# A change to a kernel

A Trainium2 kernel in Tile. Each change is traced through the code before it is run; then its result is given, and at the end why.

## The inputs

The reference program's inputs, by name, type and shape:

~~~text
x: float32 [128, 64, 256]
adj: float32 [64, 64]
L0_gnn_Wg0: float32 [256, 256]
L0_gnn_bg0: float32 [256]
L0_gnn_Wg1: float32 [256, 256]
L0_gnn_bg1: float32 [256]
L0_gnn_Wih: float32 [4, 1024, 256]
L0_gnn_Whh: float32 [4, 1024, 256]
L0_gnn_bih: float32 [4, 1024]
L0_gnn_bhh: float32 [4, 1024]
L1_gnn_W1: float32 [512, 256]
L1_gnn_b1: float32 [512]
L1_gnn_g1: float32 [512]
L1_gnn_be1: float32 [512]
L1_gnn_W2: float32 [256, 512]
L1_gnn_b2: float32 [256]
L1_gnn_g2: float32 [256]
L1_gnn_be2: float32 [256]
L2_gnn_W_lin: float32 [256, 256]
L2_gnn_W_val: float32 [256, 256]
L2_gnn_a: float32 [4, 64]
L2_gnn_W_out: float32 [256, 256]
L2_gnn_src: int32 [512]
L2_gnn_dst: int32 [512]
L3_gnn_W1: float32 [256, 128]
L3_gnn_b1: float32 [128]
L3_gnn_W2: float32 [128, 256]
L3_gnn_b2: float32 [256]
~~~

## The kernel

This version passes the check below. Parts that the changes do not touch are left out, as marked.

~~~python
from contextlib import ExitStack
import concourse.bass as bass
import concourse.tile as tile
from concourse import mybir
from concourse._compat import with_exitstack
F32 = mybir.dt.float32
I32 = mybir.dt.int32
AF = mybir.ActivationFunctionType
ALU = mybir.AluOpType
AX = mybir.AxisListType
PSUM = bass.MemoryType.PSUM
N = 64
NB = 128
D = 256
P = 128
E = 512
NT = NB * N // P
EPS = 2.0 ** -24
SAFMIN = 2.0 ** -126
BIG = 1.0e4
LEAF = 16
QL_FIRST = 32
QL_CHUNK = 16
QL_ROUNDS = 28
SWEEPS = 30
def sweep_start(s):
    return max(0, (s - 4) // 2)
def _const_blocks():
# ... lines 29 to 48 left out
    out["start"] = np.broadcast_to(np.array([[sweep_start(s) for s in range(SWEEPS)]]), (N, SWEEPS))
    out["half"] = p % 32 // LEAF == np.arange(2)[None, :]
    out["onezero"] = np.broadcast_to(np.array([[1, 0]]), (N, 2))
    out["k4a"] = np.broadcast_to(np.array([[0, 1, 1, 0]]), (N, 4))
    out["k4c"] = np.broadcast_to(np.array([[1, 0, 0, 1]]), (N, 4))
    return {k: np.ascontiguousarray(v, np.float32) for k, v in out.items()}
def const_array():
    import numpy as np
    blocks = _const_blocks()
    at, pos = 0, {}
    for k, v in blocks.items():
        pos[k] = (at, v.shape[1])
        at += v.shape[1]
    return np.concatenate(list(blocks.values()), axis=1), pos
CONST_POS = const_array()[1]
CONST_COLS = sum(w for _, w in CONST_POS.values())
def u(ap):
    return ap.bitcast(I32)
class Eigh:
    def __init__(self, tc, keep, tmp, psum, consts, ident, ones):
        self.tc, self.nc = tc, tc.nc
        self.keep, self.tmp, self.psum = keep, tmp, psum
        self.ident, self.ones = ident[:N, :N], ones[:N, :N]
        self.consts = consts
        self.bank = "eps"
        self.junk = keep.tile([N, N], F32, tag="junk", name="junk")
    def c(self, name):
        at, w = CONST_POS[name]
        return self.consts[:, at : at + w]
    def t(self, tag, w=1, bufs=None):
        return self.tmp.tile([N, w], F32, tag=tag, name=tag, bufs=bufs)
    def ps(self, w=N, rows=N):
        return self.psum.tile([P, 512], F32, tag=self.bank, name=self.bank)[:rows, :w]
    def tt(self, o, a, b, op):
        self.nc.vector.tensor_tensor(o, a, b, op)
    def mul(self, o, a, b):
        self.tt(o, a, b, ALU.mult)
    def ts(self, o, a, s1, op0, s2=None, op1=ALU.bypass):
        if s2 is None:
            self.nc.vector.tensor_scalar(o, a, s1, None, op0)
        else:
            self.nc.vector.tensor_scalar(o, a, s1, s2, op0, op1)
    def stt(self, o, a, s, b, op0, op1):
        self.nc.vector.scalar_tensor_tensor(o, a, s, b, op0, op1)
    def dot(self, acc, a, b):
        w = a.free_size()
        self.nc.vector.tensor_tensor_reduce(
            out=self.junk[:, :w], in0=a, in1=b, scale=1.0, scalar=0.0,
            op0=ALU.mult, op1=ALU.add, accum_out=acc,
        )
    def put(self, o, mask, data):
        self.nc.vector.copy_predicated(o, u(mask), data)
    def copy(self, o, a):
        self.nc.vector.tensor_copy(o, a)
    def recip(self, o, a):
        self.nc.vector.reciprocal(o, a)
    def mm(self, o, lhsT, rhs):
        self.nc.tensor.matmul(o, lhsT, rhs, start=True, stop=True)
    def twice_sqrt(self, o, h):
        w = h.free_size()
        s, r = self.t("sq_s", w), self.t("sq_r", w)
        self.nc.scalar.activation(s, h, AF.Sqrt)
        self.recip(r, s)
        if w == 1:
            self.stt(o, h, r, s, ALU.mult, ALU.add)
        else:
            self.mul(r, h, r)
            self.tt(o, r, s, ALU.add)
    def abs(self, o, a):
        self.stt(o, a, -1.0, a, ALU.mult, ALU.max)
    def half_sign(self, o, a):
        self.ts(o, a, 0.0, ALU.is_ge, 0.5, ALU.subtract)
    def rows_of(self, o, col, n):
        dg, ps = self.t("dg", N), self.ps(n)
        self.ts(dg[:, :n], self.c(f"diag{n}"), col, ALU.mult)
        self.mm(ps, self.c(f"same{n}"), dg[:, :n])
        self.copy(o, ps)
    def blocks(self, o, x, n, masks):
        for g in range(N // n):
            self.ts(o[:, g * n : (g + 1) * n], x, masks[:, g : g + 1], ALU.mult)
    def transposed(self, o, x):
        ps = self.ps()
        self.nc.tensor.transpose(ps, x, self.ident)
        self.copy(o, ps)
# ... lines 133 to 168 left out
    def ql_first(self, d, e, neg, l):
        L = LEAF
# ... lines 171 to 181 left out
    def ql_step(self, d, e, Z, flip, neg):
        L = LEAF
        iota = self.c("iota")[:, :L]
        T = self.t
# ... lines 186 to 304 left out
        cc, ct, same, one = (T(k) for k in ("vcc", "vct", "vsame", "vone"))
# ... lines 306 to 350 left out
    def leaf_ql(self, d, e, Z, flip):
        tc, nc = self.tc, self.nc
        neg = self.keep.tile([N, LEAF], F32, tag="neg", name="neg")
        left = self.keep.tile([1, 1], I32, tag="left", name="left")
        def unfinished(at_most):
            l, ps = self.t("l"), self.ps(1, 1)
            self.ql_first(d, e, neg, l)
            self.ts(l, l, 50.0, ALU.is_lt)
            self.mm(ps, self.ones[:, 0:1], l)
            self.nc.vector.tensor_scalar(left, ps, 0.5, float(at_most), ALU.is_gt, ALU.mult)
            return nc.values_load(left[0:1, 0:1], min_val=0, max_val=at_most)
# ... lines 362 to 368 left out
    def merge(self, n, Qbd, dcol, erow, Qout, lam):
# ... lines 370 to 399 left out
        QT = T("mQT", N)
# ... lines 401 to 502 left out
        def below(o, at):
            self.ts(den, dd, at, ALU.subtract)
            self.recip(den, den)
            self.dot(sm, den, zk)
            self.ts(o, sm, rho, ALU.mult, -1.0, ALU.is_lt)
# ... lines 508 to 532 left out
        DT = T("DT", N)[:, :n]
# ... lines 534 to 570 left out
        S = T("S", N)[:, :n]
# ... lines 572 to 578 left out
    def block_transpose(self, o, x, n):
        if n == 32:
            self.nc.vector.transpose(o, x)
        else:
            self.transposed(o, x)
    def products(self, QT, Q64, U, UT):
        self.copy(QT[:, 1, :], QT[:, 0, :])
        self.copy(Q64[:, 1, :], Q64[:, 0, :])
        for o, a, b in ((U, QT, Q64), (UT, Q64, QT)):
            ps = self.ps(N, P)
            self.mm(ps, a.rearrange("p k i -> p (k i)"), b[:, 0, :])
            self.copy(o, ps)
    def from_leaves(self, d16, e16, Z, flip, e, QT, U, UT):
        k = self.keep
        self.leaf_ql(d16, e16, Z, flip)
        bd = k.tile([N, N], F32, tag="gqbd", name="gqbd")
        Q32 = k.tile([N, 32], F32, tag="gq32", name="gq32")
        Q64 = k.tile([N, 2, N], F32, tag="gq64", name="gq64")
        dcol, lam, lam2 = (k.tile([N, 1], F32, tag=t, name=t) for t in ("gdcol", "glam", "glam2"))
# ... lines 598 to 603 left out
class FastEigh(Eigh):
# ... lines 605 to 618 left out
    def qt(self, tag, shape):
        return self.ql.tile([N] + shape, F32, tag=tag, name=tag)
    def twice_sqrt(self, o, h):
        y = self.t("ts_y", h.free_size())
        self.rsqrt(y, h)
        self.stt(o, h, 2.0, y, ALU.mult, ALU.mult)
    def tridiagonal(self, A0, QT, e, dcol):
        gt, idn = self.c("gt"), self.ident
        H = self.keep.tile([N, N], F32, tag="Hh", name="Hh")
        self.copy(H, idn)
        T = self.keep.tile([N, 3 * N], F32, tag="AQR", name="AQR")
        A, R = T[:, :N], T[:, 2 * N :]
# ... lines 631 to 675 left out
    def leaf_ql_fast(self, d16, e16, flip, Z, bad):
        L, T, v = LEAF, self.t, self.nc.vector
        keep = lambda tag, shape: self.keep.tile([N] + shape, F32, tag=tag, name=tag)
        big = self.qt
        DE = keep("DE", [3, L])
        D, DF, E2 = (DE[:, k, :] for k in range(3))
        self.keep_d = D
        CS = big("CS", [2, SWEEPS, L])
        GA = big("GA", [SWEEPS, L])
        GE = big("GE", [SWEEPS, L])
        NG = big("NG", [SWEEPS + 1, L])
        LA = keep("LA", [SWEEPS + 1])
# ... lines 688 to 695 left out
        def first(s):
            dd, ab, act = T("qdd", L), T("qab", L), T("qact", L)
            self.mul(dd[:, : L - 1], D[:, : L - 1], D[:, 1:])
            self.stt(ab[:, : L - 1], dd[:, : L - 1], -1.0, dd[:, : L - 1], ALU.mult, ALU.max)
            self.ts(ab[:, : L - 1], ab[:, : L - 1], -EPS * EPS, ALU.mult, -SAFMIN, ALU.add)
            self.tt(NG[:, s, : L - 1], E2[:, : L - 1], ab[:, : L - 1], ALU.is_ge)
            self.stt(act[:, : L - 1], NG[:, s, : L - 1], 100.0, iox, ALU.mult, ALU.add)
            v.tensor_reduce(LA[:, s : s + 1], act[:, : L - 1], AX.X, ALU.min)
        for s in range(SWEEPS):
# ... lines 705 to 725 left out
            G, C = GA[:, s, :], CS[:, 0, s, :]
# ... lines 727 to 730 left out
            X_, R_ = RP, En
# ... lines 732 to 742 left out
            S = CS[:, 1, s, :]
# ... lines 744 to 773 left out
        SG = big("qSG", [SWEEPS + 1, L])
        Q = big("qQ", [SWEEPS, L])
        one = big("qone", [SWEEPS, L])
# ... lines 777 to 791 left out
        S = CS[:, 1, :, : L - 1]
# ... lines 793 to 816 left out
    def rotate(self, z, c, s, k):
        a, b = (self.t(t, LEAF)[:, : 2 * k].rearrange("p (k j) -> p k j", j=2) for t in ("za", "zb"))
        z = z.rearrange("p (k j) -> p k j", j=2)
        self.tt(a, z, c[:, :, None].to_broadcast([N, k, 2]), ALU.mult)
        self.tt(b, z, s[:, :, None].to_broadcast([N, k, 2]), ALU.mult)
        self.tt(z[:, :, 1], a[:, :, 1], b[:, :, 0], ALU.add)
        self.tt(z[:, :, 0], a[:, :, 0], b[:, :, 1], ALU.subtract)
    def last_pair(self, D, el, flip, l2):
        T, L = self.t, LEAF
# ... lines 826 to 850 left out
        cc, ct, same, one = (T(k) for k in ("vcc", "vct", "vsame", "vone"))
# ... lines 852 to 873 left out
        self.put(x1, flip, r2)
        self.copy(x2, r2)
        self.put(x2, flip, r1)
        self.put(dl, l2, x1)
        self.put(dn, l2, x2)
        o = T("vo", 2)
        self.copy(o, self.c("onezero"))
        self.put(o, l2.to_broadcast([N, 2]), v2)
        return o
    def merge_fast(self, n, Qbd, dcol, erow, Qout, lam, bad):
        T, v = self.t, self.nc.vector
        diag, same, grp = self.c(f"diag{n}"), self.c(f"same{n}"), self.c(f"grp{n}")
        W = lambda tag, bufs=None: T(tag, N, bufs=bufs)[:, :n]
        rho, sg = T("rho"), T("sg")
        for g in range(N // n):
            k = g * n + n // 2 - 1
            if g == 0:
                self.ts(rho, erow[:, k : k + 1], grp[:, g : g + 1], ALU.mult)
            else:
                self.stt(rho, erow[:, k : k + 1], grp[:, g : g + 1], rho, ALU.mult, ALU.add)
        self.half_sign(sg, rho)
        self.ts(sg, sg, 2.0, ALU.mult)
        self.abs(rho, rho)
        self.ts(rho, rho, 2.0, ALU.mult)
        dg, sel, sb = W("dg"), T("sel", N), T("selb", N)
        self.ts(dg, diag, dcol, ALU.mult)
        self.ts(sb, self.c(f"bot{n}"), sg, ALU.mult)
        self.tt(sel, sb, self.c(f"top{n}"), ALU.add)
        ps = self.ps(2 * N).rearrange("p (k i) -> p k i", k=2)[:, :, :n]
        self.mm(ps[:, 0, :], same, dg)
        self.mm(ps[:, 1, :], sel, Qbd[:, :n])
        dz = T("dz", 2 * N, bufs=1).rearrange("p (k i) -> p k i", k=2)[:, :, :n]
        self.copy(dz[:, 0, :], ps[:, 0, :])
        self.ts(dz[:, 1, :], ps[:, 1, :], 2.0 ** -0.5, ALU.mult)
        yield
        dr, zr = dz[:, 0, :], dz[:, 1, :]
        tol, mx, small, keep, zk, z2 = T("tol"), T("mm1"), W("small"), W("keep", 1), W("zk", 1), W("zsq")
        v.tensor_reduce(mx, dz, AX.XY, ALU.max, apply_absolute_value=True)
        self.ts(tol, mx, 8.0 * EPS, ALU.mult)
        self.abs(small, zr)
        self.ts(small, small, rho, ALU.mult, tol, ALU.is_le)
        self.ts(keep, small, -1.0, ALU.mult, 1.0, ALU.add)
        self.mul(z2, zr, zr)
        self.mul(zk, z2, keep)
        kc, zc, sz, nk, zc2 = T("kc", bufs=1), T("zc", bufs=1), T("sz"), T("nk"), T("zc2")
        self.dot(kc, keep, diag)
        self.dot(zc, zr, diag)
        v.tensor_reduce(sz, zk, AX.X, ALU.add)
        v.tensor_reduce(nk, keep, AX.X, ALU.add)
        both, off, d0 = W("both", 1), W("off", 1), W("d0m", 1)
        self.ts(both, keep, kc, ALU.mult)
        self.tt(off, both, diag, ALU.is_gt)
        self.ts(d0, dr, dcol, ALU.subtract)
        yield
        lhs, rhs = W("lhs"), W("rhs")
        self.mul(zc2, zc, zc)
        self.stt(lhs, d0, zc, zr, ALU.mult, ALU.mult)
        self.abs(lhs, lhs)
        self.ts(rhs, z2, zc2, ALU.add, tol, ALU.mult)
        self.tt(lhs, rhs, lhs, ALU.is_ge)
        self.mul(lhs, lhs, off)
        v.tensor_reduce(mx, lhs, AX.X, ALU.max)
        self.tt(bad, bad, mx, ALU.max)
        self.ts(mx, nk, 1.5, ALU.is_lt)
        self.tt(bad, bad, mx, ALU.max)
        cand, nxt, has, gap, gn = W("candm"), T("nxt"), T("has"), T("gap"), T("gn")
        self.stt(cand, dr, dcol, small, ALU.is_le, ALU.max)
        self.stt(cand, cand, BIG, dr, ALU.mult, ALU.add)
        v.tensor_reduce(nxt, cand, AX.X, ALU.min)
        self.ts(has, nxt, BIG / 2, ALU.is_lt)
        self.mul(gap, sz, rho)
        self.tt(gn, nxt, dcol, ALU.subtract)
        self.put(gap, has, gn)
        self.ts(zk, zk, rho, ALU.mult)
        yield
        dd, df, den = W("ddm", 1), W("dfm"), W("den")
        v.memset(dd, BIG)
        self.put(dd, both, d0)
        mid, lo, hi, org, sm, ng, right = (T(k, bufs=1) for k in ("mid", "lo", "hw", "org", "smr", "ng", "right"))
        def below(o, at, than):
            self.ts(den, dd, at, ALU.subtract)
            self.recip(den, den)
            self.dot(sm, den, zk)
            self.tt(o, sm, than, ALU.is_lt)
        sn, ns = T("sn"), T("ns")
        v.memset(ns, -1.0)
        self.ts(mid, gap, 0.5, ALU.mult)
        below(ng, mid, ns)
        self.tt(right, ng, has, ALU.mult)
        self.mul(right, right, kc)
        self.copy(org, dcol)
        self.put(org, right, nxt)
        self.ts(df, dr, org, ALU.subtract)
        self.copy(hi, gap)
        self.put(hi, has, mid)
        self.ts(sn, right, -2.0, ALU.mult, 1.0, ALU.add)
        self.ts(ns, sn, -1.0, ALU.mult)
        self.ts(df, df, sn, ALU.mult)
        self.put(dd, both, df)
        v.memset(lo, 0.0)
        yield 2
        for bit in range(30, -1, -1):
            self.ts(u(mid), u(lo), 1 << bit, ALU.bitwise_or)
            below(ng, mid, ns)
            self.stt(ng, mid, hi, ng, ALU.is_le, ALU.mult)
            self.put(lo, ng, mid)
            if bit % 2 == 0:
                yield 4.2
        self.ts(lo, lo, 1e-30, ALU.max, sn, ALU.mult)
        self.ts(df, dr, org, ALU.subtract)
        self.put(dd, both, df)
        delta = W("delta", 1)
        self.ts(delta, dd, lo, ALU.subtract)
        self.copy(lam, dcol)
        self.tt(mid, org, lo, ALU.add)
        self.put(lam, kc, mid)
        DT, num, dn = W("DT"), W("num"), W("dnm")
        self.block_transpose(DT, delta, n)
        yield
        v.memset(num, 1.0)
        self.put(num, both, DT)
        self.ts(dn, diag, -2.0, ALU.mult, 1.0, ALU.add)
        self.ts(d0, d0, -1.0, ALU.mult)
        self.put(dn, off, d0)
        self.recip(dn, dn)
        self.mul(num, num, dn)
        w = n
        while w > 1:
            w //= 2
            self.mul(num[:, :w], num[:, :w], num[:, w : 2 * w])
        zh = T("zh")
        self.ts(num[:, 0:1], num[:, 0:1], 1e-30, ALU.max)
        self.twice_sqrt(zh, num[:, 0:1])
        self.half_sign(zc, zc)
        self.mul(zh, zh, zc)
        self.ts(dg, diag, zh, ALU.mult)
        ps = self.ps(n)
        self.mm(ps, same, dg)
        V, nn, rn, nkc = W("V", 1), T("nn"), T("rn"), T("nkc")
        self.recip(V, delta)
        self.mul(V, V, ps)
        yield
        self.mul(V, V, both)
        self.dot(nn, V, V)
        self.ts(nn, nn, 1e-30, ALU.max)
        self.rsqrt(rn, nn)
        self.ts(V, V, rn, ALU.mult)
        self.ts(nkc, kc, -1.0, ALU.mult, 1.0, ALU.add)
        self.stt(V, diag, nkc, V, ALU.mult, ALU.add)
        S, bd, bt = W("S"), T("bd", N), T("bt", N)
        self.block_transpose(S, V, n)
        self.blocks(bd, Qbd[:, :n], n, grp)
        self.transposed(bt, bd)
        yield
        ps = self.ps(n)
        self.mm(ps, bt, S)
        self.copy(Qout, ps)
    def steps(self, A, U, UT):
        k = self.keep
        kt = lambda tag, shape: k.tile([N] + shape, F32, tag=tag, name=tag)
        QT, e, dcol = kt("QT", [2, N]), kt("e", [N]), kt("dcol", [1])
        d16, e16, Z0, flip = kt("d16", [LEAF]), kt("e16", [LEAF]), kt("Z0", [LEAF]), kt("flip", [1])
        bad = kt("bad", [1])
        self.state = d16, e16, Z0, flip, e, QT
        self.bad = bad
        self.nc.vector.memset(e, 0.0)
        yield from self.tridiagonal(A, QT[:, 0, :], e, dcol)
        self.leaves(dcol, e, d16, e16, Z0, flip)
        yield
        Z = kt("Z", [LEAF])
        self.copy(Z, Z0)
        yield from self.leaf_ql_fast(d16, e16, flip, Z, bad)
        self.ql_done = True
        bd, Q32, Q64 = kt("qbd", [N]), kt("q32", [32]), kt("q64", [2, N])
        lam, lam2 = kt("lam", [1]), kt("lam2", [1])
        for g in range(2):
            self.ts(bd[:, g * LEAF : (g + 1) * LEAF], Z, self.c("half")[:, g : g + 1], ALU.mult)
        self.dot(dcol, self.keep_d, self.c("d16"))
        yield
        yield from self.merge_fast(32, bd, dcol, e, Q32, lam, bad)
        self.blocks(bd, Q32, 32, self.c("grp32"))
        yield
        yield from self.merge_fast(64, bd, lam, e, Q64[:, 0, :], lam2, bad)
        self.products(QT, Q64, U, UT)
def inv_sqrt(nc, pool, o, h, eps=0.0):
    s = pool.tile(list(h.shape), F32, tag="is_s", name="is_s")
    r = pool.tile(list(h.shape), F32, tag="is_r", name="is_r")
    if eps:
        t = pool.tile(list(h.shape), F32, tag="is_t", name="is_t")
        nc.vector.tensor_scalar(t, h, eps, None, ALU.add)
        h = t
    nc.scalar.activation(s, h, AF.Sqrt, scale=0.25)
    nc.vector.reciprocal(r, s)
    nc.vector.tensor_tensor(r, r, h, ALU.mult)
    nc.vector.scalar_tensor_tensor(r, r, 0.25, s, ALU.mult, ALU.add)
    nc.vector.reciprocal(o, r)
class Norm:
    def __init__(self, nc, pool, X, n, act=False):
        self.nc, self.pool, self.X, self.n, self.act = nc, pool, X, n, act
        self.todo = []
    def add(self, t, src, n=1):
        nc = self.nc
        if not self.todo:
            self.mv = self.pool.tile([P, self.n, 2], F32, tag="ln_mv", name="ln_mv")
        x = self.X[:, t : t + n, :].rearrange("p n d -> p (n d)")
        nc.vector.tensor_tensor(x, src, x, ALU.add)
        for k in range(t, t + n):
            st = self.pool.tile([P, 6], F32, tag="ln_st", name="ln_st")
            nc.vector.bn_stats(st, self.X[:, k, :])
            nc.vector.bn_aggr(self.mv[:, len(self.todo), :], st)
            self.todo.append(k)
        if len(self.todo) == self.n:
            self.flush()
    def flush(self):
        nc, n = self.nc, len(self.todo)
        rs = self.pool.tile([P, self.n], F32, tag="ln_rs", name="ln_rs")
        inv_sqrt(nc, self.pool, rs[:, :n], self.mv[:, :n, 1], 1e-5)
        if self.act:
            sh = self.pool.tile([P, self.n], F32, tag="ln_sh", name="ln_sh")
            nc.vector.scalar_tensor_tensor(sh[:, :n], self.mv[:, :n, 0], -1.0, rs[:, :n], ALU.mult, ALU.mult)
        for k, t in enumerate(self.todo):
            x = self.X[:, t, :]
            if self.act:
                nc.scalar.activation(x, x, AF.Identity, bias=sh[:, k : k + 1], scale=rs[:, k : k + 1])
                continue
            nc.vector.tensor_scalar(x, x, self.mv[:, k, 0:1], rs[:, k : k + 1], ALU.subtract, ALU.mult)
        self.todo = []
@with_exitstack
def tile_adj_resnorm(ctx: ExitStack, tc: tile.TileContext, I: dict, out: bass.AP, layers: int = 4):
    nc = tc.nc
    v, s, te = nc.vector, nc.scalar, nc.tensor
    const = ctx.enter_context(tc.tile_pool(name="const", bufs=1))
    def load(name, shape, src, eng=nc.sync, dtype=F32):
        t = const.tile(shape, dtype, tag=name, name=name)
        eng.dma_start(t, src)
        return t
    bda = const.tile([P, P], F32, tag="bda", name="bda")
    v.memset(bda, 0.0)
    for b in range(2):
        (nc.sync, s)[b].dma_start(bda[b * N : (b + 1) * N, b * N : (b + 1) * N], I["adjT"])
    kio = lambda w: w.rearrange("(k p) f -> p k f", p=P)
    beyond, head = ExitStack(), ExitStack()
    ho = beyond.enter_context(tc.tile_pool(name="ho", bufs=1, side="right"))
    hn = beyond.enter_context(tc.tile_pool(name="hn", bufs=2, side="right"))
    lh = head.enter_context(tc.tile_pool(name="lh", bufs=1, side="right"))
    b0c = lh.tile([P, 2], F32, tag="b0c", name="b0c")
    s.dma_start(b0c, I["bg0"].rearrange("o (c p) -> p (o c)", p=P))
    wg0 = lh.tile([P, 2, D], F32, tag="wg0", name="wg0")
    nc.sync.dma_start(wg0, kio(I["Wg0"]))
    X = const.tile([P, NT, D], F32, tag="X", name="X")
    xt = I["x"].rearrange("(t b) n d -> (b n) t d", b=2)
    nc.sync.dma_start(X[:, :4, :], xt[:, :4, :])
    ident = load("ident", [P, P], I["ident"], s)
    adj = load("adj", [N, N], I["adj"], s)
    wg1 = lh.tile([P, 2, D], F32, tag="wg1", name="wg1")
    nc.sync.dma_start(wg1, kio(I["Wg1"]))
    b2c = lh.tile([P, D], F32, tag="b2c", name="b2c")
    s.dma_start(b2c, I["bg1"].partition_broadcast(P).rearrange("p o d -> p (o d)"))
    bl = lh.tile([P, 4, 8], F32, tag="bl", name="bl")
    bh = lh.tile([P, 4, 8], F32, tag="bh", name="bh")
    s.dma_start(bl, I["bih"])
    s.dma_start(bh, I["bhh"])
    cst = load("cst", [N, CONST_COLS], I["consts"], nc.gpsimd)
    ones = const.tile([P, P], F32, tag="ones", name="ones")
    v.memset(ones, 1.0)
    EDGE = (("GG", E), ("lg", E), ("kp", E + 1), ("br", E + 1), ("ix", 4))
    WE = sum(w for _, w in EDGE)
    dram = ctx.enter_context(tc.tile_pool(name="dram", bufs=1, space=bass.MemoryType.DRAM))
    edge_d = dram.tile([P, WE], F32, tag="edge_d", name="edge_d")
    attn_d = dram.tile([N * N + E, 2 * P], F32, tag="attn_d", name="attn_d")
    def edge_tables(t):
        at, o = 0, {}
        for name, w in EDGE:
            o[name] = t[:, at : at + w]
            at += w
        return [o[k] for k in ("GG", "lg", "kp", "br")] + [o["ix"].bitcast(I32)]
    bdah = const.tile([P, P], F32, tag="bdah", name="bdah")
    bdu, bdut = bda, bdah
    ek = ctx.enter_context(tc.tile_pool(name="ek", bufs=1))
    et = ctx.enter_context(tc.tile_pool(name="et", bufs=1))
    own = ExitStack()
    eps = own.enter_context(tc.tile_pool(name="eps", bufs=1, space=PSUM))
    def col(tag):
        return ek.tile([P, 1], F32, tag=tag, name=tag)
    def psum(rows, w):
        return eps.tile([P, 512], F32, tag="eps", name="eps")[:rows, :w]
    A = ek.tile([N, N], F32, tag="A", name="A")
    def degrees():
        with tc.tile_pool(name="e0", bufs=1) as e0:
            cs_, deg, dg, jk = col("cs_"), col("deg"), col("dg"), e0.tile([P, P], F32, tag="jk", name="jk")
            v.tensor_reduce(cs_, bda, AX.X, ALU.add)
            ps = psum(P, 1)
            te.matmul(ps, bda, ones[:, 0:1], start=True, stop=True)
            v.tensor_tensor(deg, ps, cs_, ALU.add)
            v.tensor_tensor(jk, bda, ident, ALU.mult)
            v.tensor_reduce(dg, jk, AX.X, ALU.add)
            v.tensor_tensor(deg, deg, dg, ALU.subtract)
            deg1, dinv, dv = col("deg1"), col("dinv"), e0.tile([P, P], F32, tag="dv_", name="dv_")
            v.tensor_scalar(deg1, deg, 1.0, None, ALU.add)
            inv_sqrt(nc, et, dinv, deg1)
            v.tensor_scalar(dv, ident, dinv, None, ALU.mult)
            ps = psum(P, P)
            te.matmul(ps, ones, dv, start=True, stop=True)
            v.tensor_tensor(jk, bda, ident, ALU.add)
            v.scalar_tensor_tensor(bdah, jk, dinv, ps, ALU.mult, ALU.mult)
            dpos = col("dpos")
            v.tensor_scalar(dpos, deg, 0.0, None, ALU.is_gt)
            v.tensor_scalar(deg1, deg, 1e-30, None, ALU.max)
            inv_sqrt(nc, et, dinv, deg1)
            v.tensor_tensor(dinv, dinv, dpos, ALU.mult)
            v.tensor_scalar(dv, ident, dinv, None, ALU.mult)
            dr = psum(N, N)
            te.matmul(dr, ones[:N, :N], dv[:N, :N], start=True, stop=True)
            v.tensor_tensor(A, adj, bda[:N, :N], ALU.add)
            v.tensor_scalar(jk[:N, :N], ident[:N, :N], deg[:N], None, ALU.mult)
            v.scalar_tensor_tensor(A, A, -0.5, jk[:N, :N], ALU.mult, ALU.add)
            v.scalar_tensor_tensor(A, A, dinv[:N], dr, ALU.mult, ALU.mult)
    U = ek.tile([P, N], F32, tag="U", name="U")
    UT = ek.tile([P, N], F32, tag="UT", name="UT")
    fast = FastEigh(tc, ek, et, eps, cst, ident, ones)
    pieces = fast.steps(A, U, UT) if layers > 3 else iter(())
    owed, seen = [0.0], [0]
    mark = [v.memset(ek.tile([1, 1], F32, tag="mark", name="mark"), 0.0).ins]
    fast.ql_done = layers < 4
    PACE = 1.9
    def pump(n):
        owed[0] += n
        body = nc.cur_bb.bb.instructions
        for i in reversed(body[seen[0] :]):
            if i.engine == mark[0].engine:
                mark[0] = i
                break
        with tc.issue_after(mark[0]):
            while owed[0] > 0:
                owed[0] -= next(pieces, None) or 2.6
        seen[0] = len(body)
    def sort_edges(gk, gp):
        def gt_(tag, shape, dtype=F32, bufs=None):
            return gk.tile(shape, dtype, tag=tag, name=tag, bufs=bufs)
        edge_s = gt_("edge_s", [P, WE])
        GG, lg, kp, br, ix = edge_tables(edge_s)
        pmod = gt_("pmod", [P, 1])
        s.dma_start(pmod, I["pmod"])
        ei, ef = gt_("PM", [P, 2, E], I32), gt_("ef", [P, 2, E])
        for k, name in enumerate(("src", "dst")):
            nc.gpsimd.dma_start(ei[:, k, :], I[name].partition_broadcast(P))
        v.tensor_copy(ef, ei)
        ec, ecf = gt_("ec", [P, 2, 4], I32), gt_("ecf", [P, 2, 4])
        for k, name in enumerate(("src", "dst")):
            nc.gpsimd.dma_start(ec[:, k, :], I[name].rearrange("(k p) -> p k", p=P))
        v.tensor_copy(ecf, ec)
        it, itf = gt_("row0", [P, E], I32), gt_("itf", [P, E])
        nc.gpsimd.iota(it, pattern=[[1, E]], base=0, channel_multiplier=0)
        v.tensor_copy(itf, it)
        ic, icf = gt_("ic", [P, 4], I32), gt_("icf", [P, 4])
        nc.gpsimd.iota(ic, pattern=[[P, 4]], base=0, channel_multiplier=1)
        v.tensor_copy(icf, ic)
        kr, kc, cmp, rank = gt_("kr", [P, E]), gt_("kc", [P, 4]), gt_("cmp_", [P, E]), gt_("rank_", [P, 4])
        for k, e_, i_ in ((kr, ef, itf), (kc, ecf, icf)):
            v.scalar_tensor_tensor(k, e_[:, 0, :], float(N), e_[:, 1, :], ALU.mult, ALU.add)
            v.scalar_tensor_tensor(k, k, float(E), i_, ALU.mult, ALU.add)
        PM = gt_("PM", [P, 4, E])
        for k in range(4):
            v.tensor_scalar(cmp, kr, kc[:, k : k + 1], None, ALU.is_lt)
            v.tensor_reduce(rank[:, k : k + 1], cmp, AX.X, ALU.add)
            v.tensor_scalar(PM[:, k, :], itf, rank[:, k : k + 1], None, ALU.is_equal)
        row = [gt_(k, [P, E]) for k in ("row0", "itf")]
        for w in range(2):
            ps = gp.tile([P, 512], F32, tag="ps", name="ps")
            for k in range(4):
                lb = gt_("lb", [P, P], bufs=2)
                v.tensor_scalar(lb, ones, ecf[:, w, k : k + 1], None, ALU.mult)
                te.matmul(ps, lb, PM[:, k, :], start=(k == 0), stop=(k == 3))
            v.tensor_copy(row[w], ps)
        wk = gt_("PM", [P, 4, E])
        key, kd, cnt, last = (wk[:, k, :] for k in range(4))
        v.scalar_tensor_tensor(key, row[1], float(N), row[0], ALU.mult, ALU.add)
        v.memset(kd[:, 0:1], 0.0)
        v.tensor_tensor(kd[:, 1:], key[:, 1:], key[:, : E - 1], ALU.is_equal)
        v.memset(last, 1.0)
        v.tensor_tensor_scan(cnt, kd, last, 0.0, ALU.mult, ALU.add)
        v.tensor_scalar(last[:, : E - 1], kd[:, 1:], -1.0, 1.0, ALU.mult, ALU.add)
        sc_ = gt_("sc_", [P, 4, 2])
        ps = gp.tile([P, 512], F32, tag="ps", name="ps")
        for k in range(4):
            for w, o in enumerate((key, last)):
                te.matmul(ps[:, 2 * k + w : 2 * k + w + 1], o[:, k * P : (k + 1) * P], ident[:, 0:1], start=True, stop=True)
        v.tensor_copy(sc_.rearrange("p k w -> p (k w)"), ps[:, :8])
        v.tensor_scalar(icf, icf, float(N * N), None, ALU.add)
        v.tensor_tensor(kc, sc_[:, :, 0], icf, ALU.subtract)
        v.tensor_tensor(kc, kc, sc_[:, :, 1], ALU.mult)
        v.tensor_tensor(kc, kc, icf, ALU.add)
        v.tensor_copy(ix, kc)
        v.memset(kp, 0.0)
        v.tensor_tensor(kp[:, 1:E], row[0][:, 1:], row[0][:, : E - 1], ALU.is_equal)
        v.tensor_scalar(br, kp, 1.0, 1e30, ALU.subtract, ALU.mult)
        OS, OD = gt_("kr", [P, E]), gt_("ef", [P, E])
        v.tensor_scalar(OS, row[0], pmod, None, ALU.is_equal)
        v.tensor_scalar(OD, row[1], pmod, None, ALU.is_equal)
        v.tensor_tensor(GG, OS, OD, ALU.add)
        ps = gp.tile([P, 512], F32, tag="ps", name="ps")
        te.matmul(ps[:N, :], adj, OS[:N, :], start=True, stop=True)
        pick = gt_("cmp_", [P, E])[:N]
        v.tensor_tensor(pick, ps[:N, :], OD[:N, :], ALU.mult)
        ps = gp.tile([P, 512], F32, tag="ps", name="ps")
        te.matmul(ps, ones[:N, :], pick, start=True, stop=True)
        v.scalar_tensor_tensor(OD, ps, 1e-8, cnt, ALU.add, ALU.mult)
        s.activation(lg, OD, AF.Ln)
        v.tensor_tensor(lg, lg, last, ALU.mult)
        v.tensor_scalar(last, last, 1.0, 1e30, ALU.subtract, ALU.mult)
        v.tensor_tensor(lg, lg, last, ALU.add)
        nc.sync.dma_start(edge_d, edge_s)
    fast.ql = head.enter_context(tc.tile_pool(name="eq", bufs=1, side="right"))
    with tc.tile_pool(name="lw", bufs=1) as lw, tc.tile_pool(
        name="l0c", bufs=1
    ) as lc, tc.tile_pool(name="l0p", bufs=2, space=PSUM) as pp, tc.tile_pool(
        name="l0r", bufs=1, space=PSUM
    ) as pr, tc.tile_pool(name="l0q", bufs=4, space=PSUM) as pq:
        G = 4 * D
        TG = 16
        W = TG * P
        def load_x(g):
            for q in range(g == 0, TG // 4):
                t0 = g * TG + q * 4
                nc.sync.dma_start(X[:, t0 : t0 + 4, :], xt[:, t0 : t0 + 4, :])
        def weights(p):
            wi = lw.tile([P, 2, G], F32, tag="wi", name="wi", bufs=2)
            nc.sync.dma_start(wi, kio(I["WihT"][p - 1]))
            wh = None
            if p > 1:
                wh = lw.tile([P, 2, G], F32, tag="wh", name="wh")
                nc.sync.dma_start(wh, kio(I["WhhT"][p - 1]))
            return wi, wh
        load_x(0)
        v.tensor_tensor(bl, bl, bh, ALU.add)
        negc = lw.tile([P, 2, N], F32, tag="negc", name="negc")
        b0w = lc.tile([P, 2, 512], F32, tag="h1", name="b0w")[:, :, :P]
        rs = lw.tile([P, 1], F32, tag="rs", name="rs")
        ps = pp.tile([P, 512], F32, tag="ps", name="ps")
# ... lines 1313 to 1316 left out
        ps = pp.tile([P, 512], F32, tag="ps", name="ps")
        te.matmul(ps[:, :1], bda, ones[:, 0:1], start=True, stop=True)
        v.tensor_copy(rs, ps[:, :1])
        ps = pp.tile([P, 512], F32, tag="ps", name="ps")
        for c in range(2):
            te.matmul(ps[:, :D], b0w[:, c, :], wg1[:, c, :], start=(c == 0), stop=(c == 1))
        v.scalar_tensor_tensor(b2c, ps[:, :D], rs, b2c, ALU.mult, ALU.add)
        ln = Norm(nc, hn, X, 8)
        def convolve(g, H):
            for q in range(TG // 4):
                axT = lc.tile([P, 2, 512], F32, tag="ay", name="axT")
                for k in range(2):
                    ps = pp.tile([P, 512], F32, tag="ps", name="ps")
# ... lines 1330 to 1334 left out
                h1 = lc.tile([P, 2, 512], F32, tag="h1", name="h1")
                for c in range(2):
                    ps = pp.tile([P, 512], F32, tag="ps", name="ps")
# ... lines 1338 to 1343 left out
                y2 = lc.tile([P, 4, D], F32, tag="ay", name="y2")
                for j in range(0, 4, 2):
                    ps = pp.tile([P, 512], F32, tag="ps", name="ps")
# ... lines 1347 to 1353 left out
                for c in range(2):
                    ps = pp.tile([P, 512], F32, tag="ps", name="ps")
# ... lines 1356 to 1361 left out
        def windows(l0, H, p, w, side):
# ... lines 1363 to 1367 left out
            for b0, b1, n0, n1 in parts:
                M = (b1 - b0) * (n1 - n0) * TG
                at = lambda c, k: hn[:, c, b0:b1, n0 * p + k : (n1 - 1) * p + k + 1 : p, :]
                cst_ = l0.tile([P, 2, 512], F32, tag="lc", name="lc", bufs=2)
                hst = None
                for k in range(p):
                    hnew = l0.tile([P, 2, 512], F32, tag="lh", name="lh", bufs=2) if k < p - 1 else None
                    gates, left = {}, 8 if k else 6
                    for gt in (0, 1, 3, 2):
                        if gt == 1 and k == 0:
                            continue
                        gates[gt] = l0.tile([P, 2, 512], F32, tag="gate", name="gate", bufs=5)
                        for c in range(2):
                            left -= 1
                            o = gt * 2 + c
                            ps = pq.tile([P, 512], F32, tag="pq", name="pq")[:, :M]
# ... lines 1384 to 1412 left out
        def residual(g, H, pool, tag):
            hj = H.rearrange("p c (m j) -> p c j m", j=TG)
            for j in range(0, TG, 2):
                ps = pool.tile([P, 512], F32, tag=tag, name=tag)
                for i in range(2):
                    for c in range(2):
                        te.transpose(ps[:, i * D + c * P : i * D + (c + 1) * P], hj[:, c, j + i, :], ident)
                ln.add(g * TG + j, ps, 2)
                yield
        def paced(steps, n, over):
            have = [0.0]
            def go(w):
                have[0] += w * n / over
                while have[0] >= 1:
                    have[0] -= 1
                    next(steps, None)
            return go
        new_h = lambda g: (ho if g % 2 else lc).tile([P, 2, W], F32, tag="H", name="H")
        H = new_h(0)
# ... lines 1432 to 1435 left out
        with tc.tile_pool(name="gk", bufs=1) as gk:
            sort_edges(gk, pp)
        LOAD = {p: (TG * 2 * (N // p) / 512) * (6 + 16 * (p - 1)) for p in range(1, 5)}
        with tc.tile_pool(name="l0g", bufs=1) as l0:
            back = iter(())
            for g in range(NT // TG):
# ... lines 1442 to 1447 left out
                if g < NT // TG - 1:
                    if g < NT // TG - 2:
                        load_x(g + 2)
                    H = new_h(g + 1)
# ... lines 1452 to 1462 left out
    def finish():
        nc.sync.dma_start(out.rearrange("(t b) n d -> (b n) t d", b=2), X)
    keep1, only1 = ExitStack(), ExitStack()
    own1 = lambda where, **k: where.enter_context(tc.tile_pool(reuse_waits="tile", **k))
    ly = own1(keep1, name="l1y", bufs=1)
    own2 = lambda where, **k: own1(where, side="right", **k)
    dram = keep1.enter_context(tc.tile_pool(name="l1d", bufs=1, space=bass.MemoryType.DRAM))
    lw, sm = own2(only1, name="l1w", bufs=1), own2(only1, name="l1s", bufs=2)
    pp = own1(only1, name="l1p", bufs=7, space=PSUM)
    def lload(name, shape, src, eng=nc.sync):
        t = lw.tile(shape, F32, tag=name, name=name)
        eng.dma_start(t, src)
        return t
    NQ = NT // 4
    Y = [ly.tile([P, 2, 512], F32, tag=f"Y{q}", name="Y") for q in range(NQ)]
# ... lines 1478 to 1481 left out
    st1 = lw.tile([P, 4, NQ, 6], F32, tag="st1", name="st1")
    st2 = lw.tile([P, 2, NQ, 6], F32, tag="st2", name="st2")
    xd = [dram.tile([P, 4, D], F32, tag=f"xd{q}", name=f"xd{q}") for q in range(NQ)]
    def affine(tag, st, vec, n):
        mv = sm.tile([P, n, 2], F32, tag=tag + "mv", name=tag + "mv")
        for c in range(n):
            v.bn_aggr(mv[:, c, :], st[:, c].rearrange("p q k -> p (q k)"))
        sc = ly.tile([P, n], F32, tag=tag + "sc", name=tag + "sc")
        sh = ly.tile([P, n], F32, tag=tag + "sh", name=tag + "sh")
        t = sm.tile([P, n], F32, tag=tag + "t", name=tag + "t")
        v.tensor_scalar(t, mv[:, :, 1], 1e-5, None, ALU.add)
        inv_sqrt(nc, sm, sc, t)
        v.tensor_tensor(sc, sc, vec[:, 1, :], ALU.mult)
        v.tensor_tensor(t, mv[:, :, 0], vec[:, 0, :], ALU.add)
        v.tensor_tensor(t, vec[:, 0, :], t, ALU.subtract)
        v.tensor_tensor(t, t, sc, ALU.mult)
        v.tensor_tensor(sh, t, vec[:, 2, :], ALU.add)
        return sc, sh
    def xq(q):
        return X[:, q * 4 : q * 4 + 4, :]
    def first(q, c):
        return Y[q][:, c, :] if c < 2 else xq(q).rearrange("p j d -> p (j d)")[:, (c - 2) * 512 : (c - 1) * 512]
    back = residual(NT // TG - 1, H, pp, "ps")
    for q in range(NQ):
        nc.sync.dma_start(xd[q], xq(q))
        at = sm.tile([P, 2, 512], F32, tag="at", name="at")
        for k in range(2):
            ps = pp.tile([P, 512], F32, tag="ps", name="ps")
# ... lines 1510 to 1513 left out
        for c in range(4):
            ps = pp.tile([P, 512], F32, tag="ps", name="ps")
# ... lines 1516 to 1521 left out
    zero = sm.tile([P, 1024], F32, tag="at", name="zero")
# ... lines 1523 to 1526 left out
    for q in range(NQ):
        h = sm.tile([P, 4, 512], F32, tag="h", name="h")
# ... lines 1529 to 1531 left out
        for c in range(2):
            ps = pp.tile([P, 512], F32, tag="ps", name="ps")
# ... lines 1534 to 1541 left out
    def last_pass():
        ln = Norm(nc, sy, X, 8, act=True)
        def normed(h):
            y = sy.tile([P, 2, 2 * P], F32, tag="y", name="y")
            for c in range(2):
                s.activation(y[:, c, :], Y[h // 2][:, c, h % 2 * 2 * P : (h % 2 + 1) * 2 * P], AF.Identity,
                             bias=sh2[:, c : c + 1], scale=sc2[:, c : c + 1])
            return y
        y = normed(0)
        for h in range(2 * NQ):
            ps = pp.tile([P, 512], F32, tag="m", name="m")
# ... lines 1553 to 1565 left out
    def spread():
        for bd, m in ((bdu, U), (bdut, UT)):
            for b in range(2):
                r = slice(b * N, (b + 1) * N)
                v.tensor_copy(bd[r, r], m[r, :])
    with tc.tile_pool(name="eps3", bufs=1, space=PSUM) as eps:
        again = ek.tile([1, 1], I32, tag="again", name="again")
# ... lines 1573 to 1578 left out
        with tc.For_i(0, nc.values_load(again[0:1, 0:1], min_val=0, max_val=1)):
            with tc.tile_pool(name="gk2", bufs=1) as gk2, tc.tile_pool(name="gt2", bufs=1) as gt2, tc.tile_pool(
# ... lines 1581 to 1585 left out
    HT = NT // 2
    HU = HT // 2
    with ExitStack() as l2:
        scoring, valuing = ExitStack(), ExitStack()
        lt = own1(l2, name="l2t", bufs=1, side="right")
        dl = l2.enter_context(tc.tile_pool(name="l2d", bufs=1, space=bass.MemoryType.DRAM))
# ... lines 1592 to 1595 left out
        edge_s = lt.tile([P, WE], F32, tag="edge_s", name="edge_s")
        nc.sync.dma_start(edge_s, edge_d)
        GG, lg, kp, br, ix = edge_tables(edge_s)
        heads = lt.tile([P, 2], F32, tag="heads", name="heads")
        s.dma_start(heads, I["heads"].rearrange("p (h n) -> p h n", n=N)[:, :, 0])
        acol = lt.tile([P, 2], F32, tag="acol", name="acol")
        s.dma_start(acol, I["acol"])
        wqv = lt.tile([P, 2, 2 * D], F32, tag="wqv", name="wqv")
        nc.sync.dma_start(wqv, kio(I["WqvT"]))
        wo = lt.tile([P, 2, D], F32, tag="wo", name="wo")
        nc.sync.dma_start(wo, kio(I["WoT"]))
        az = lt.tile([P, 2, 3 * HU - 1], F32, tag="az", name="az")
# ... lines 1608 to 1614 left out
        xvd = [dl.tile([P, 2, D], F32, tag=f"xv{k}", name=f"xv{k}") for k in range(NT // 2)]
# ... lines 1616 to 1618 left out
        def after(ins, those, how=mybir.DependencyClass.Sync):
            for i in those:
                tc.add_manual_dep(ins.ins, i.ins.name, mybir.DependencyInfo(how, mybir.DependencyReason.DATA),
                                  reason="together")
        def products():
            k, c, xs, ready = late.pop()
            half, u_ = divmod(k, HU)
            if u_ == 0 and c == 0:
                sc[half] = [pc.tile([P, 512], F32, tag="sc", name="sc") for _ in range(2)]
            mms = []
            for b in range(2):
                for i in range(2):
                    q = 32 * (2 * b + i)
                    mms.append(te.matmul(sc[half][c][q : q + 32, :], az[:, c, HU - 1 - u_ : 3 * HU - 1 - u_],
                                         xs[b, i], start=(u_ == 0), stop=(u_ == HU - 1)))
            after(mms[0], ready)
            if u_ == HU - 1 and c == 1:
                next(soft[half])
            return mms[0]
        def transposed(k):
            ps = pp.tile([P, 512], F32, tag="m", name="m")
            for i in range(2):
                for c in range(2):
                    te.transpose(ps[:, i * D + c * P : i * D + (c + 1) * P], X[:, 2 * k + i, c * P : (c + 1) * P], ident)
            xT = sx.tile([P, 2, 2, P], F32, tag="xT", name="xT", bufs=1)
            v.tensor_copy(xT.rearrange("p i c n -> p (i c n)"), ps)
            return xT
        def maps(k, xT):
            xq, xv = [], sx.tile([P, 2, D], F32, tag="xv", name="xv")
            for i in range(2):
                ps = pp.tile([P, 512], F32, tag="m", name="m")
                for c in range(2):
                    te.matmul(ps, xT[:, i, c, :], wqv[:, c, :], start=(c == 0), stop=(c == 1))
                xq.append(sx.tile([P, D], F32, tag="xq", name="xq", bufs=4))
                taken.append(s.copy(xq[i], ps[:, :D]))
                s.copy(xv[:, i, :], ps[:, D:])
            nc.sync.dma_start(xvd[k], xv)
            return xq
        def scores():
            K = NT // 2
# ... lines 1659 to 1661 left out
            for k in range(K):
                xn = None
                for c in range(2):
                    xs, pl = {}, [pg.tile([P, 2, 512], F32, tag="l", name="l") for _ in range(2)]
# ... lines 1666 to 1673 left out
                    for b, i in four:
                        x = xs[b, i] = sx.tile([P, E], F32, tag="xs", name="xs", bufs=6)
# ... lines 1676 to 1689 left out
        def softmax(half, es):
            for c in range(2):
                es.append(sm.tile([P, E], F32, tag="se", name="se"))
                v.tensor_tensor(es[c], sc[half][c], lg, ALU.add)
            yield
            for c, e in enumerate(es):
                f = sm.tile([P, 2, E], F32, tag="sf", name="sf", bufs=1)[:, 0, :]
# ... lines 1697 to 1707 left out
        def table(es):
            at = sm.tile([P, 2, E], F32, tag="sf", name="at", bufs=1).rearrange(
                "p a b -> p (a b)").rearrange("p (k b u c i) -> p k b u c i", k=4, b=2, u=HU, c=2)
            for c, e in enumerate(es):
                ps = pp.tile([P, 512], F32, tag="m", name="m")
# ... lines 1713 to 1716 left out
            for k in range(4):
                nc.gpsimd.indirect_dma_start(
                    out=attn_d[:, :], out_offset=bass.IndirectOffsetOnAxis(ap=ix[:, k : k + 1], axis=0),
                    in_=at[:, k].rearrange("p b u c i -> p (b u c i)"), in_offset=None)
        def fetch(half):
            M2[half] = lw.tile([P, N, P], F32, tag="M2", name="M2", bufs=2)
            for n0 in range(0, N, 16):
                for b in range(2):
                    nc.sync.dma_start(
                        M2[half][b * N : (b + 1) * N, n0 : n0 + 16, :],
                        attn_d[: N * N, b * P : (b + 1) * P].rearrange("(d n) q -> d n q", n=N)[:, n0 : n0 + 16, :])
        def load(k):
            half, u_ = divmod(k, HU)
            m = sm.tile([P, 2, 2, 2, N], F32, tag="mc", name="mc")
            s.copy(m.rearrange("p c i h n -> p (c i h) n"),
                   M2[half][:, :, u_ * 8 : u_ * 8 + 8].rearrange("p n q -> p q n"))
            x = sm.tile([P, 2, D], F32, tag="xr", name="xr", bufs=3)
            nc.gpsimd.dma_start(x, xvd[k])
            return m, x
        def mixed(m, x):
            yT = sm.tile([P, 2, 2, P], F32, tag="yT", name="yT")
            for b in range(2):
                r = slice(b * N, (b + 1) * N)
                py = pp.tile([P, 512], F32, tag="m", name="m")
# ... lines 1741 to 1748 left out
        def values():
            K = NT // 2
            now, yT = load(0), None
            for k in range(K + 1):
# ... lines 1753 to 1758 left out
                if k:
                    po = bank() if bank else pp.tile([P, 512], F32, tag="m", name="m")
# ... lines 1761 to 1765 left out
        def run(*steps):
            for x in steps:
                next(x, None)
# ... lines 1769 to 1788 left out
        with tc.tile_pool(name="l3w", bufs=1) as l3w, tc.tile_pool(name="l3s", bufs=2) as s3, tc.tile_pool(
            name="l3p", bufs=6, space=PSUM
        ) as p3:
            bank = lambda: p3.tile([P, 512], F32, tag="ps", name="ps")
            w1 = l3w.tile([P, 2, P], F32, tag="w31", name="w31")
            nc.sync.dma_start(w1, kio(I["W31"]))
            w2 = l3w.tile([P, D], F32, tag="w32", name="w32")
            nc.sync.dma_start(w2, I["W32"])
            b1 = l3w.tile([P, 1], F32, tag="b31", name="b31")
            nc.sync.dma_start(b1, I["b31"])
            nb1 = l3w.tile([P, P], F32, tag="nb1", name="nb1")
            nc.sync.dma_start(nb1, I["b31"].rearrange("p o -> (p o)").partition_broadcast(P))
            cb = l3w.tile([P, D], F32, tag="cb", name="cb")
            nc.sync.dma_start(cb, I["b32"].partition_broadcast(P).rearrange("p o d -> p (o d)"))
            def constants():
                v.tensor_scalar(nb1, nb1, -1.0, None, ALU.mult)
                ps = bank()
                te.matmul(ps[:, :D], b1.to_broadcast([P, P]), w2, start=True, stop=True)
                te.matmul(ps[:, D : D + 1], bdut, ones[:, 0:1], start=True, stop=True)
                ru = l3w.tile([P, 1], F32, tag="ru", name="ru")
                v.tensor_copy(ru, ps[:, D : D + 1])
                v.tensor_tensor(cb, cb, ps[:, :D], ALU.add)
                v.tensor_scalar(cb, cb, ru, None, ALU.mult)
# ... lines 1812 to 1815 left out
            def basis(q):
                ag[q] = s3.tile([P, 2, 512], F32, tag="ag", name="ag")
                for k in range(2):
                    ps = bank()
                    for j in range(4):
                        te.matmul(ps[:, j * P : (j + 1) * P], X[:, q * 4 + j, k * P : (k + 1) * P], bdu,
                                  start=True, stop=True)
                    s.copy(ag[q][:, k, :], ps)
                for j in range(4):
                    nc.gpsimd.tensor_tensor(X[:, q * 4 + j, :], X[:, q * 4 + j, :], cb, ALU.add)
            def first_map(q):
                ps, a = bank(), ag.pop(q)
                for j in range(4):
                    for k in range(2):
                        te.matmul(ps[:, j * P : (j + 1) * P], a[:, k, j * P : (j + 1) * P], w1[:, k, :],
                                  start=(k == 0), stop=(k == 1))
                h[q] = s3.tile([P, 4, P], F32, tag="h3", name="h3")
                v.tensor_tensor(h[q], four(ps), nb1[:, None, :].to_broadcast([P, 4, P]), ALU.max)
            def back(q):
                ps, a = bank(), h.pop(q)
                for j in range(4):
                    te.matmul(ps[:, j * P : (j + 1) * P], a[:, j, :], bdut, start=True, stop=True)
                uh[q] = s3.tile([P, 4, P], F32, tag="uh", name="uh")
                s.copy(uh[q], four(ps))
            def second_map(q):
                a = uh.pop(q)
                for j in range(0, 4, 2):
                    ps = bank()
                    for i in range(2):
                        te.matmul(ps[:, i * D : (i + 1) * D], a[:, j + i, :], w2, start=True, stop=True)
                    ln3.add(q * 4 + j, ps, 2)
                nc.sync.dma_start(ov[:, q * 4 : q * 4 + 4, :], X[:, q * 4 : q * 4 + 4, :])
            def blocks():
                NQ = NT // 4
                for q in range(NQ + 3):
                    for k, stage in enumerate((basis, first_map, back, second_map)):
                        if 0 <= q - k < NQ:
                            stage(q - k)
                    yield
# ... lines 1855 to 1903 left out
def kernel(**inputs):
# ... lines 1905 to 1908 left out
    aps = {
        k[3:-5]: nc.dram_tensor(k, a.shape, mybir.dt.from_np(a.dtype), kind="ExternalInput").ap()
        for k, a in arrays.items()
    }
    out = nc.dram_tensor("out_0_dram", (NB, N, D), F32, kind="ExternalOutput").ap()
# ... lines 1914 to 1918 left out
~~~

## The check

Each version is built for the chip and then run in the instruction-level simulator with its race detector on. The run must end, and the outputs must be finite and agree with the reference within bounds. A version can fail by a data race, a semaphore race, a deadlock, NaN or inf, wrong values, a read of memory that it has not written, or a refusal by the build. The simulator fills memory that was never written with NaN and refuses most reads of bytes that still belong to an earlier tile. Tile gives a tile its slot at its first write; tiles of one tag take their slots in the order in which the code first writes them, while other ready work may be reordered; a deadlock over slots is found when the kernel is built.

## Change 1, to the kernel above

~~~diff
--- before.py
+++ after.py
@@ -1087,7 +1087,7 @@
     def flush(self):
         nc, n = self.nc, len(self.todo)
         rs = self.pool.tile([P, self.n], F32, tag="ln_rs", name="ln_rs")
-        inv_sqrt(nc, self.pool, rs[:, :n], self.mv[:, :n, 1], 1e-5)
+        nc.gpsimd.tensor_scalar(rs[:, :n], self.mv[:, :n, 1], 1e-5, -0.5, ALU.add, ALU.pow)
         if self.act:
             sh = self.pool.tile([P, self.n], F32, tag="ln_sh", name="ln_sh")
             nc.vector.scalar_tensor_tensor(sh[:, :n], self.mv[:, :n, 0], -1.0, rs[:, :n], ALU.mult, ALU.mult)
~~~

### Trace

1. The diff has one hunk, in `Norm.flush`. The call `inv_sqrt(nc, self.pool, rs[:, :n], self.mv[:, :n, 1], 1e-5)` is replaced by `nc.gpsimd.tensor_scalar(rs[:, :n], self.mv[:, :n, 1], 1e-5, -0.5, ALU.add, ALU.pow)`. It touches the tiles `ln_mv` (read) and `ln_rs` (first write). Tags `is_s`, `is_r` and `is_t` are no longer requested by `Norm`. No PSUM bank, DRAM tensor or index changes.

2. Formula. The old body made `t = h + 1e-5`, `s` = sqrt(0.25·t), `r = 1/s`, `r = r·t`, `r = 0.25·r + s`, `o = 1/r`. With an exact root q = sqrt(t): s = q/2, r = 2/q, r·t = 2q, 0.25·2q + q/2 = q, o = 1/q. The new line has op0 add with 1e-5 and op1 pow with -0.5, so (var + 1e-5)^-0.5 = 1/q. The scalar order matches the `ts` helper, which passes `s1, s2, op0, op1`. The value is the same, and the old approximation of the root is dropped.

3. Can the base be zero or negative? Slot 1 of each `mv` pair is the variance from `bn_aggr`; the old code took a square root and a reciprocal of that same sum. A variance is a mean of squares, so the base is at least about 1e-5 and the power at most about 316. No NaN or infinity arises from it.

4. Operand shapes and memory. `self.mv` is `[P, self.n, 2]` in F32, so `self.mv[:, :n, 1]` is `[128, n]` with a step of two elements, 8 bytes. `rs[:, :n]` is `[128, n]` with step 1. For `Norm(nc, hn, X, 8)`, n = 8 at a full flush. The pool `hn` is made without `space=PSUM`, so both tiles are in SBUF. The PSUM source `src` is used only in `add`, on VectorE. The Trainium skill's GPSIMD page denies that engine PSUM; this instruction has no such operand. The 8-byte step meets the GPSIMD page's limit for cheap reads.

5. Does GpSimd accept the power operation? The printed code runs `nc.gpsimd.tensor_tensor` in `basis`, but shows no `pow`; the body of `rsqrt` is left out. The Trainium skill does not say whether `pow` is legal there. The engine runs software kernels over fp32 data, and both scalars are plain immediates. No printed line refuses it, and this stays the open point of the change.

6. Who writes `mv` before the new read? First trip of `add` with n = 2: `todo` is empty, so `ln_mv` is made; k = t writes `mv[:, 0, :]`, k = t + 1 writes `mv[:, 1, :]`. Middle trip: `todo` has 4 entries, so indices 4 and 5 are written. Last trip: indices 6 and 7, and `len(self.todo) == self.n` calls `flush`. All eight variances are written by `nc.vector.bn_aggr` before the read in program order. The writer is VectorE and the reader GpSimd; the tiles are tracked, so the dependency gets a semaphore wait. A partial flush reads only `:n`, with n = `len(self.todo)`.

7. Who reads `rs`? On the plain path, VectorE's `tensor_scalar(x, x, self.mv[:, k, 0:1], rs[:, k : k + 1], ...)`; on the `act` path, the `sh` instruction and ScalarE's `activation` with `scale=rs[:, k : k + 1]`. Columns 0 to n-1 are all written by the one new instruction. Each reader is on another engine and receives a tracked wait.

8. Could the Q7 cores race each other? The GPSIMD page warns that one core may start the next Pool instruction while others still write. The instruction keeps every partition on its own core, and nothing on GpSimd in `flush` reads `rs`. The neighbour in the last stage, `basis`, works on `X` and `cb`. `X` is tracked against the norm's accesses.

9. Slots. `ln_rs` gets its slot at the Pool write instead of the vector reciprocal. In `hn`, `bufs=2`: flush 1 takes one slot, flush 2 the other, flush 3 waits for flush 1's readers, which are earlier instructions depending only on `mv`, `rs` and `X`. Could an in-order Pool queue close a cycle? A later Pool operation waits behind the power, and the power waits only on earlier `bn_aggr` work and earlier readers. No backward wait appears. Space: three small tags disappear, so usage falls.

10. `pump` picks `mark` by `i.engine == mark[0].engine`, a VectorE instruction. `flush` now traces fewer VectorE instructions, yet its closing `tensor_scalar` calls and the bn work remain there, so the mark still finds one. `issue_after` edges point to an already traced instruction.

11. Weighing: dataflow, shapes, slots and values close. The riskiest access is GpSimd's read of `mv[:, :n, 1]` after VectorE's `bn_aggr`, closed by tracking of the `ln_mv` tile. The remaining risk is a refusal of `pow` on that engine, which no printed line supports. The version is expected to pass.

Verdict before the run: it passes the check (chance of passing: 77 in 100).

### Result

The version was refused by the build.

~~~text
AssertionError: tensor_scalar on nc.gpsimd: op0=add and op1=pow must each be one of bypass, add, subtract, mult, max, min, is_equal, is_gt, is_ge, is_le, is_lt, the Pool engine's TENSOR_SCALAR op set (neuron-cc: NCC_IXCG966 "Instruction engine check failed (Pool)"; a bit-vector op pair is a Vector-engine-only form there, NCC_IBIR766). not_equal and the bit-vector ops run on nc.vector.tensor_scalar; divide, pow, mod and abs_max on neither engine's tensor_scalar
  line 1428, in go: next(steps, None)
  line 1420, in residual: ln.add(g * TG + j, ps, 2)
  line 1086, in add: self.flush()
  line 1090, in flush: nc.gpsimd.tensor_scalar(rs[:, :n], self.mv[:, :n, 1], 1e-5, -0.5, ALU.add, ALU.pow)
~~~

## Trying a fix

The build refuses the line the change added in `flush`: `tensor_scalar on nc.gpsimd` with `op0=add and op1=pow`. `add` is in the printed Pool set; `pow` is not, and the message rules it out on VectorE's `tensor_scalar` too. It is met when `residual` calls `ln.add(g * TG + j, ps, 2)`: four calls add two entries each, `len(self.todo) == self.n` holds at 8, and `flush` traces the instruction. Step 5 left this point open, and step 11 judged it harmless. Moving the line to VectorE would not help, and restoring `inv_sqrt` would undo the aim. A repair can supply (var + 1e-5)^-0.5 on GpSimd from the listed operations. A seed from the exponent bits with Newton steps does so. No other printed line uses `pow`.

~~~diff
--- before.py
+++ after.py
@@ -1088,5 +1088,14 @@
         nc, n = self.nc, len(self.todo)
         rs = self.pool.tile([P, self.n], F32, tag="ln_rs", name="ln_rs")
-        nc.gpsimd.tensor_scalar(rs[:, :n], self.mv[:, :n, 1], 1e-5, -0.5, ALU.add, ALU.pow)
+        hv = self.pool.tile([P, self.n], F32, tag="ln_hv", name="ln_hv")
+        nw = self.pool.tile([P, self.n], F32, tag="ln_nw", name="ln_nw")
+        y, h, a = rs[:, :n], hv[:, :n], nw[:, :n]
+        nc.gpsimd.tensor_scalar(h, self.mv[:, :n, 1], 1e-5, 0.5, ALU.add, ALU.mult)
+        nc.gpsimd.tensor_scalar(u(y), u(h), -0.5, 1593268703.0, ALU.mult, ALU.add)
+        for _ in range(3):
+            nc.gpsimd.tensor_tensor(a, y, y, ALU.mult)
+            nc.gpsimd.tensor_tensor(a, a, h, ALU.mult)
+            nc.gpsimd.tensor_scalar(a, a, -1.0, 1.5, ALU.mult, ALU.add)
+            nc.gpsimd.tensor_tensor(y, y, a, ALU.mult)
         if self.act:
             sh = self.pool.tile([P, self.n], F32, tag="ln_sh", name="ln_sh")
~~~

Only `add` and `mult` remain, both in the listed set. The seed is within about 3.5 percent; three steps bring that to about 1.8e-3, 5e-6 and then fp32 rounding. Rounding the large integers in fp32 only disturbs the seed by about 1e-5. Two small tags stand where `inv_sqrt` had three, so space fits. The new risk is the Pool instruction that reads and writes `I32` with float scalars: a build rule or another conversion could break it. Chance of passing: 80 in 100.

The patched version passed the check.

The run confirms that the check accepts the fourteen GpSimd instructions and that the outputs stay within bounds; it was not run on a chip. The fault is cured for the check: no `pow` is left. Given up is the single instruction, and the exact formula becomes an approximation. The try's "step 11 judged it harmless" is too strong: step 11 kept "The remaining risk is a refusal of `pow`". The printed code shows no other place to mend.

## Why change 1 failed

The rule is in the build's message: each op of a `tensor_scalar` on `nc.gpsimd` must belong to the Pool engine's set for that instruction, whatever its operands and values. Before the change, `inv_sqrt` stayed clear of it: its root was a ScalarE `activation` with `AF.Sqrt`, and the rest ran on VectorE through `reciprocal`, additions and multiplications, so no ALU op beyond those was asked of either engine.

On a chip. The build refuses this version, so no program exists and nothing reaches a chip.

The trace in hindsight. Step 5 asked the deciding question, "Does GpSimd accept the power operation?", and left it as "the open point of the change", noting that "No printed line refuses it", which is no ground for a yes. That the engine "runs software kernels over fp32 data" was taken as support, though loadable kernels do not make every op legal in one instruction form. It also cited `nc.gpsimd.tensor_tensor` in `basis`, which is a different form with `ALU.add`, so it said nothing about `tensor_scalar` with `pow`.

The printed code does not state the op set. It does give warning: no printed line of the kernel uses `ALU.pow`, none runs `tensor_scalar` on `nc.gpsimd`, and `inv_sqrt` spends an activation and several VectorE instructions on this very quantity. Step 11 then called the read of `mv[:, :n, 1]` the riskiest access and set the refusal of `pow` aside as one "which no printed line supports". No printed line supported acceptance either, so the expected pass rested on nothing shown.

The formula and operand shapes in steps 2 and 4 hold, but they could not rescue an illegal op. The patched version keeps the quantity and the engine and changes only how the root is formed.

To carry over. When a change puts arithmetic into an engine's `tensor_scalar`, check each ALU op against the set that this instruction form allows on that engine. Neither legal operands nor another form running there settles it: here the build refused `pow` in `tensor_scalar` on `nc.gpsimd` and accepted `add` and `mult` in the same form.
